# A change to a kernel

A Trainium2 kernel in raw Bass. Each change is traced through the code before it is run; then its result is given, and at the end why.

## The inputs

The reference program's inputs, by name, type and shape:

~~~text
x: float32 [8, 256, 256]
ctx_1024: float32 [8, 256, 256]
g_xattn: float32 [1]
g_ffn: float32 [1]
L0_xattn_Wq: float32 [256, 256]
L0_xattn_Wk: float32 [256, 256]
L0_xattn_Wv: float32 [256, 256]
L0_ffn_clip_x: float32 [1]
L0_ffn_clip_down: float32 [1]
L0_ffn_w_gate: float32 [704, 256]
L0_ffn_w_up: float32 [704, 256]
L0_ffn_w_down: float32 [256, 704]
~~~

## The kernel

This version passes the check below. Parts that the changes do not touch are left out, as marked.

~~~python
from contextlib import ExitStack
import concourse.bass as bass
from concourse import mybir
P = 128
F32 = mybir.dt.float32
BF16 = mybir.dt.bfloat16
I16 = mybir.dt.int16
ALU = mybir.AluOpType
ACT = mybir.ActivationFunctionType
AX = mybir.AxisListType
B, S, D, I = 8, 256, 256, 704
KT = D // P
QT = S // P
NT = B * QT
HALF = B * S // 2
CH = 512
FULL = I // P
REST = I - FULL * P
SLOTS = FULL + 1
STEPS = NT // 2
LAST = B - 1
HQ_BUFS = 3
QMAX = 127.0
LN_EPS = 1e-5
MASKED = -1e30
SCORE_SCALE = float(D) ** -0.5
WARM_AT_START = 10
WARM_BEFORE_MAX = 2
WARM_AT_BARRIER2 = 7
FIRST_SLOTS = 6
SECOND_ACT_SLOTS = 7
THIRD_ACT_SLOTS = 7
def gated_block(nc, x, xc_in, wq_in, wk_in, wvT_in, scalars_in, wgu_in, wd_in, out):
    assert S == 256 and D == 256 and REST == P // 2 and B == 8 and HALF == 2 * CH
    with ExitStack() as stack:
        def sb(name, shape, dt=F32):
            return stack.enter_context(nc.sbuf_tensor(name, shape, dt))
        def sem(name):
            return stack.enter_context(nc.semaphore(name))
        xs = sb("xs", [P, NT, D])
        shared = sb("shared", [P, (2 * FULL + 1) * HALF])
        XC = B * 2 * KT * S
        xc = shared[:, 0:XC].rearrange("p (b n t s) -> p b n t s", b=B, n=2, t=KT)
        wgu = shared[:, XC:XC + SLOTS * 2 * D].rearrange("p (s n d) -> p s n d", s=SLOTS, n=2)
        hid = shared[:].rearrange("p (s n) -> p s n", n=HALF)
        wq_sb = sb("wq_sb", [P, KT, D])
        wk_sb = sb("wk_sb", [P, KT, D])
        wvT = sb("wvT", [P, KT, D])
        wvT_g = sb("wvT_g", [P, KT, D])
        wd = sb("wd", [P, KT, SLOTS * P])
        scalars = sb("scalars", [P, 4])
        tanh_g = sb("tanh_g", [P, 2])
        exp_clip = sb("exp_clip", [P, 2])
        one_exp = sb("one_exp", [P, 2])
        sig_clip = sb("sig_clip", [P, 2])
        clip_scale = sb("clip_scale", [P, 2])
# ... lines 57 to 89 left out
        xmax_all = sb("xmax_all", [P, B - 2 + 2 * QT])
        wmax = sb("wmax", [P, SLOTS, 2])
        wscale = sb("wscale", [P, SLOTS, 2])
        winv = sb("winv", [P, SLOTS, 2])
        wgu_i16 = sb("wgu_i16", [P, 2, 2, D], I16)
        wgu_q = sb("wgu_q", [P, SLOTS, 2, D], BF16)
        wdmax = sb("wdmax", [P, KT])
        wdscale = sb("wdscale", [P, KT])
        wdinv = sb("wdinv", [P, KT])
        wd_i16 = sb("wd_i16", [P, KT, SLOTS * P], I16)
        wd_q = sb("wd_q", [P, KT, SLOTS * P], BF16)
        wguT = sb("wguT", [P, SLOTS, 2, KT, P], BF16)
        wdT = sb("wdT", [P, FULL, D], BF16)
        wdT_rest = sb("wdT_rest", [P, 2, D], BF16)
# ... lines 104 to 106 left out
        act_inv = sb("act_inv", [P, 2])
# ... lines 108 to 115 left out
        out_scale = sb("out_scale", [P, KT])
        hq_i16 = [ints[:, p * (2 * FULL + 1) * P:(p + 1) * (2 * FULL + 1) * P].rearrange("p (s n) -> p s n", n=P)
                  for p in range(HQ_BUFS)]
        hq = [sb(f"hq{p}", [P, 2 * FULL + 1, P], BF16) for p in range(HQ_BUFS)]
        ps = stack.enter_context(nc.psum_tensor("ps", [P, 8, CH], F32))
        U, V0, V1, SC, AT, X2, RB, WT = range(8)
        VB = (V0, V1, WT, V0, V1, WT, V0, V1)
        TB = (U, V0, V1, SC, X2, WT, AT, RB)
        TURN_ORDER = (5, 0, 1, 2, 4, 3, 6, 7)
        def bank(n):
            return ps[:, n, :]
        def bank2(n):
            return ps[:, n, :].rearrange("p (t d) -> p t d", t=2)
        def inverse2(b):
            return rstd2[:, b] if b < LAST - 1 else xfactor[:, B - 2 + QT * (b - B + 2):B - 2 + QT * (b - B + 3)]
        def xn2_rows(b):
            return xn2[:, QT * b:QT * (b + 1), :]
        def turned(b):
            return TURN_ORDER.index(b) + 1
        def ctxT(b):
            return xc[:, b, 0]
        def xT(b):
            return xc[:, b, 1]
        def query_bank(b, f):
            return bank(SC)[:, 0:S] if b == 0 and f == 1 else bank2(U)[:, f, :]
        x1T = xn2[:].rearrange("p t d -> p (t d)").rearrange("p (c t n) -> p c t n", c=STEPS, t=KT)
        X1T_BANKS = (6, 7, 0, 1, 2, 3, 4, 5)
        def down_half(c, t):
            if c in (0, STEPS - 1):
                return ps[:, 6 + t, 0:2 * P]
            return bank2(c - 1)[:, t, :]
# ... lines 147 to 213 left out
        x1_turned = sem("x1_turned")
        x1T_ready = sem("x1T_ready")
        col_max_done = sem("col_max_done")
        clip_diag_done = sem("clip_diag_done")
        max_spread = sem("max_spread")
        act_scale_done = sem("act_scale_done")
        act_inv_done = sem("act_inv_done")
        gu_scale_done = sem("gu_scale_done")
        xq_int_act = sem("xq_int_act")
# ... lines 223 to 232 left out
        out_scale_done = sem("out_scale_done")
        hq_int_act = sem("hq_int_act")
        hq_int_dve = sem("hq_int_dve")
        hq_int_pool = sem("hq_int_pool")
        hq_ready = sem("hq_ready")
        down_done = sem("down_done")
        res_done = sem("res_done")
        stored = sem("stored")
        X_GROUPS = ((0, 1), (1, 2), (2, 4), (4, 6), (6, 8))
        def x_group(b):
            return 0 if b == 0 else 1 if b == 1 else 1 + b // 2
        block = stack.enter_context(nc.Block())
        @block.sync
        def _(sp):
            def load_x(n):
                b0, b1 = X_GROUPS[n]
                sp.dma_start(xs[:, QT * b0:QT * b1, :], x[:, QT * b0:QT * b1, :]).then_inc(x_here[n], 16)
            def load_xc(b):
                sp.dma_start(xc[:, b], xc_in[b]).then_inc(xc_here[b - 2], 16)
            def load_wgu(n):
                sp.dma_start(wgu[:, 2 * n:2 * n + 2], wgu_in[:, 2 * n:2 * n + 2]).then_inc(wgu_here[n], 16)
            sp.dma_start(wk_sb[:], wk_in).then_inc(wk_here, 16)
            sp.dma_start(xT(0), xc_in[0, :, 1]).then_inc(xT_here[0], 16)
            sp.dma_start(ctxT(0), xc_in[0, :, 0]).then_inc(c_here[0], 16)
            load_x(1)
            sp.dma_start(xT(1), xc_in[1, :, 1]).then_inc(xT_here[1], 16)
            sp.dma_start(ctxT(1), xc_in[1, :, 0]).then_inc(c_here[1], 16)
            sp.wait_ge(wv_here, 16)
            load_x(2)
            load_xc(2)
            load_wgu(0)
            load_xc(3)
            load_wgu(1)
            load_x(3)
            load_xc(4)
            sp.dma_start(wd[:], wd_in).then_inc(wd_here, 16)
            load_xc(5)
            load_wgu(2)
            load_x(4)
            load_xc(6)
            load_xc(7)
            for c in range(STEPS - 1):
                sp.wait_ge(res_done, c + 1)
                sp.dma_start(out[:, c], x1T[:, c]).then_inc(stored, 16)
            for t in range(KT):
                sp.wait_ge(res_done, STEPS + t)
                sp.dma_start(out[:, STEPS - 1, t], x1T[:, STEPS - 1, t]).then_inc(stored, 16)
            sp.wait_ge(stored, 16 * (STEPS + 1))
        @block.gpsimd
        def _(pool):
            nc.gpsimd.memset(dense[:], 1.0).then_inc(dense_set, 1)
            nc.gpsimd.memset(ones[:], 1.0).then_inc(ones_set, 1)
            nc.gpsimd.memset(ident[:], 0.0).then_inc(zeroed, 1)
            nc.gpsimd.memset(causal[:], 0.0).then_inc(zeroed, 1)
            nc.gpsimd.memset(minus_half[:], -0.5).then_inc(consts, 1)
            pool.wait_ge(zeroed, 2)
            nc.gpsimd.affine_select(out=ident[:], in_=ident[:], compare_op=ALU.not_equal, fill=1.0, base=0,
                                    pattern=[[-1, P]], channel_multiplier=1).then_inc(consts, 1)
            nc.gpsimd.affine_select(out=causal[:, 0:P], in_=causal[:, 0:P], compare_op=ALU.is_ge, fill=MASKED, base=0,
                                    pattern=[[1, P]], channel_multiplier=-1).then_inc(consts, 1)
            pool.wait_ge(consts, 3)
            nc.gpsimd.tensor_copy(ident_bf[:], ident[:]).then_inc(consts, 1)
            nc.gpsimd.memset(wdT_rest[:], 0.0).then_inc(rest_zeroed, 1)
            nc.gpsimd.memset(xfactor[:], 1.0).then_inc(factors_set, 1)
            def inverse_deviation1(b):
                pool.wait_ge(mv1_done, b + 1)
                nc.gpsimd.tensor_scalar(var1[:, b], mv1[:, b, :, 1], LN_EPS, 1.0, ALU.add, ALU.mult).then_inc(
                    var1_done, 1)
                pool.wait_ge(var1_done, b + 1)
                nc.gpsimd.tensor_tensor(rstd1[:, b], var1[:, b], minus_half[:], ALU.pow).then_inc(rstd1_done, 1)
            def inverse_deviation2(b):
                pool.wait_ge(mv2_done, b + 1 if b < LAST else B + 1)
                nc.gpsimd.tensor_scalar(var2[:, b], mv2[:, b, :, 1], LN_EPS, 1.0, ALU.add, ALU.mult).then_inc(
                    var2_done, 1)
                pool.wait_ge(var2_done, b + 1)
                if b == LAST - 1:
                    pool.wait_ge(factors_set, 1)
                nc.gpsimd.tensor_tensor(inverse2(b), var2[:, b], minus_half[:], ALU.pow).then_inc(rstd2_done, 1)
            def apply2(b):
                nc.gpsimd.tensor_scalar(neg_mean[:, b], mv2[:, b, :, 0], -1.0, 1.0, ALU.mult, ALU.mult).then_inc(
                    neg_mean_done, 1)
                pool.wait_ge(neg_mean_done, b + 1)
                pool.wait_ge(rstd2_done, b + 1)
                for t in range(QT):
                    last = nc.gpsimd.tensor_scalar(xn2[:, QT * b + t, :], xs[:, QT * b + t, :], neg_mean[:, b, t:t + 1],
                                                   rstd2[:, b, t:t + 1], ALU.add, ALU.mult)
                last.then_inc(xn2_ready, 1)
            for b in range(3):
                inverse_deviation1(b)
            pool.wait_ge(tanh_done, 1)
            pool.wait_ge(wv_here, 16)
            nc.gpsimd.tensor_scalar(wvT_g[:].rearrange("p k d -> p (k d)"), wvT[:].rearrange("p k d -> p (k d)"),
                                    tanh_g[:, 0:1], 1.0, ALU.mult, ALU.mult).then_inc(wv_g_ready, 1)
            for b in range(B):
                if 1 <= b < LAST:
                    inverse_deviation2(b - 1)
                    apply2(b - 1)
                if b == LAST - 1:
                    pool.wait_ge(wdint_done, KT)
                    nc.gpsimd.tensor_copy(wd_q[:], wd_i16[:]).then_inc(wd_q_done, 1)
                if b + 3 < B:
                    inverse_deviation1(b + 3)
            for b in (LAST - 1, LAST):
                inverse_deviation2(b)
            for b in (LAST - 1, LAST):
                pool.wait_ge(rstd2_done, b + 1)
                pool.wait_ge(neg_dev_done, QT * (b - LAST + 2))
                for t in range(QT):
                    last = nc.gpsimd.tensor_scalar(xn2[:, QT * b + t, :], neg_dev[:, QT * (b - LAST + 1) + t, :],
                                                   inverse2(b)[:, t:t + 1], -1.0, ALU.mult, ALU.mult)
                last.then_inc(xn2_ready, 1)
            pool.wait_ge(act_inv_done, 1)
            pool.wait_ge(xn2T_ready, 2)
            nc.gpsimd.tensor_scalar(xq_i16[:, :, 2 * CH:3 * CH], xn2T[:], act_inv[:, 0:1], 1.0, ALU.mult,
                                    ALU.mult).then_inc(xq_int_pool, 1)
            pool.wait_ge(act_scale_done, 1)
            nc.gpsimd.tensor_scalar(gu_scale[:].rearrange("p s n -> p (s n)"), wscale[:].rearrange("p s n -> p (s n)"),
                                    act_scale[:, 0:1], 1.0, ALU.mult, ALU.mult).then_inc(gu_scale_done, 1)
            for i in range(FULL):
                pool.wait_ge(silu_done[1], i + 1)
                pool.wait_ge(up_out_done, i + 1)
                nc.gpsimd.tensor_tensor(hid[:, 2 * i + 1, :], up_sb[i % 2][:], silu1[i % 2][:],
                                        ALU.mult).then_inc(hid_done[1], 1)
            pool.wait_ge(act_scale_done, 2)
            nc.gpsimd.tensor_scalar(out_scale[:], wdscale[:], act_scale[:, 1:2], tanh_g[:, 1:2], ALU.mult,
                                    ALU.mult).then_inc(out_scale_done, 1)
            pool.wait_ge(act_inv_done, 2)
            for c in (2, 3):
                pool.wait_ge(hq_ready, c - 1)
                nc.gpsimd.tensor_scalar(hq_i16[c % HQ_BUFS][:, THIRD_ACT_SLOTS:, :],
                                        hid[:, THIRD_ACT_SLOTS:, c * P:(c + 1) * P], act_inv[:, 1:2], 1.0, ALU.mult,
                                        ALU.mult).then_inc(hq_int_pool, 1)
        @block.tensor
        def _(pe):
            def warm_up(products, bk):
                for _ in range(products):
                    nc.tensor.matmul(bank(bk), dense[:, 0:P], dense[:], start=True, stop=True)
            def keep_warm(products, bk):
                for _ in range(products):
                    nc.tensor.matmul(bank(bk)[:, 0:P], ones[:], ones[:], start=True, stop=True)
            def values_tile(b, k):
                weights = wvT_g if b == LAST else wvT
                for e in range(KT):
                    last = nc.tensor.matmul(bank2(VB[b])[:, k, :], ctxT(b)[:, e, k * P:(k + 1) * P], weights[:, e, :],
                                            start=(e == 0), stop=(e == KT - 1))
                return last
            def values(b):
                if b >= 2:
                    pe.wait_ge(xc_here[b - 2], 16)
                if b >= 3:
                    pe.wait_ge(vh_ready, b - 2)
                if b == LAST:
                    pe.wait_ge(wv_g_ready, 1)
                for k in range(QT):
                    last = values_tile(b, k)
                last.then_inc(v_done, 1)
            def project_queries(b):
                if b == 1:
                    pe.wait_ge(xT_here[b], 16)
                else:
                    pe.wait_ge(xc_here[b - 2], 16)
                for f in range(KT):
                    for e in range(KT):
                        last = nc.tensor.matmul(query_bank(b, f), a_sb[:, e, f * P:(f + 1) * P], xT(b)[:, e, :],
                                                start=(e == 0), stop=(e == KT - 1))
                    last.then_inc(u_done, 1)
            def spread_deviation(b):
                pe.wait_ge(rstd1_done, b + 1)
                if b >= 1:
                    pe.wait_ge(rbc_ready, b)
                for t in range(QT):
                    last = nc.tensor.transpose(bank(RB)[:, t * P:(t + 1) * P],
                                               rstd1[:, b, t:t + 1].to_broadcast([P, P]), ident[:])
                last.then_inc(rb_done, 1)
            def scores(b):
                pe.wait_ge(uT_ready, KT * (b + 1))
                for k, (c0, n) in enumerate(((0, S), (S, P))):
                    for f in range(KT):
                        last = nc.tensor.matmul(bank(SC)[:, c0:c0 + n], ctxT(b)[:, f, k * P:(k + 1) * P],
                                                uT[b % 2][:, f, k * P:S], start=(f == 0), stop=(f == KT - 1))
                last.then_inc(scores_done, 1)
            def attend(b):
                p = b % 2
                pe.wait_ge(exp_done, b + 1)
                pe.wait_ge(vh_ready, b + 1)
                if b >= 1:
                    pe.wait_ge(x1_done, b)
                nc.tensor.matmul(bank2(AT)[:, 0, :], probs0[p][:, 0:P], vh[p][:, 0, :], start=True, stop=True)
                nc.tensor.matmul(bank2(AT)[:, 1, :], probs0[p][:, P:S], vh[p][:, 0, :], start=True, stop=False)
                nc.tensor.matmul(bank2(AT)[:, 1, :], probs1[p][:], vh[p][:, 1, :], start=False,
                                 stop=True).then_inc(attn_done, 1)
            def transposes2(b):
                pe.wait_ge(xn2_ready, b + 1)
                for e in range(KT):
                    for t in range(QT):
                        last = nc.tensor.transpose(bank2(TB[b])[:, e, t * P:(t + 1) * P],
                                                   xn2[:, QT * b + t, e * P:(e + 1) * P], ident[:])
                last.then_inc(tr2_done, 1)
            def turn_gate_up(n, bk):
                pe.wait_ge(wgu_q_done, 2 * n + 2)
                view = ps[:, bk, :].bitcast(BF16).rearrange("p (s n k i) -> p s n k i", s=2, n=2, k=KT)
                for s in range(2):
                    for g in range(2):
                        for k in range(KT):
                            last = nc.tensor.transpose(view[:, s, g, k, :],
                                                       wgu_q[:, 2 * n + s, g, k * P:(k + 1) * P], ident_bf[:])
                last.then_inc(wgu_tr, 1)
            def turn_down(n, bk):
                pe.wait_ge(wd_q_done, 1)
                view = ps[:, bk, :].bitcast(BF16)[:, 0:3 * D].rearrange("p (s h) -> p s h", s=3)
                for s in range(3):
                    i0 = (3 * n + s) * P
                    for t in range(KT):
                        last = nc.tensor.transpose(view[:, s, t * P:(t + 1) * P], wd_q[:, t, i0:i0 + P], ident_bf[:])
                last.then_inc(wd_tr, 1)
            def spread_max(n, bk):
                pe.wait_ge(clip_diag_done, 2)
                pe.wait_ge(col_max_done, n + 1)
                nc.tensor.matmul(bank(bk)[:, 0:P], col_max[:, n:n + 1].to_broadcast([P, P]), clip_diag[:, n, :],
                                 start=True, stop=True).then_inc(max_spread, 1)
# ... lines 453 to 526 left out
            def gate_banks_read(half):
                return silu_done[half]
            def up_banks_read(half):
                return hid_done[0] if half == 0 else up_out_done
            def gate_input(half, c, k):
                if half == 0:
                    pe.wait_ge(xq_ready, KT * c + k + 1)
                elif k == 0:
                    pe.wait_ge(xq_ready, 2 * KT + c + 1)
            def hidden(i, half):
                for g, (read, done) in enumerate(((gate_banks_read(half), gate_done[half]),
                                                  (up_banks_read(half), up_done[half]))):
                    if i > 0:
# ... lines 540 to 555 left out
            for c in range(2):
                for g, done in enumerate((gate_done[0], up_done[0])):
                    for half in range(2):
                        rows = slice(half * REST, (half + 1) * REST)
                        for k in range(KT):
                            col = (2 * half + c) * CH
                            last = nc.tensor.matmul(ps[rows, 2 * g + c, :], wguT[:, FULL, g, k, rows],
                                                    xq[:, k, col:col + CH], start=(k == 0), stop=(k == KT - 1))
                    last.then_inc(done, 1)
# ... lines 565 to 567 left out
            def turn_x1(c):
                for t in range(KT):
                    for half in range(2):
                        last = nc.tensor.transpose(bank(X1T_BANKS[c])[:, (2 * t + half) * P:(2 * t + half + 1) * P],
                                                   xs[:, STEPS * half + c, t * P:(t + 1) * P], ident[:])
                last.then_inc(x1_turned, 1)
            pe.wait_ge(up_out_done, FULL)
# ... lines 575 to 577 left out
            turn_x1(2)
            turn_x1(3)
            pe.wait_ge(hid_done[0], FULL + 2)
            turn_x1(4)
            turn_x1(5)
            pe.wait_ge(wdT_ready, 4)
            turn_x1(6)
            turn_x1(7)
            pe.wait_ge(x1T_ready, 2)
            spread_max(1, 7)
            keep_warm(WARM_AT_BARRIER2, 6)
            def down_products(c, t, slots):
                cols = slice(t * P, (t + 1) * P)
                for i in slots:
                    if i < FULL:
                        nc.tensor.matmul(down_half(c, t), wdT[:, i, cols],
                                         hq[c % HQ_BUFS][:, 2 * i:2 * i + 2, :].rearrange("p h n -> p (h n)"),
                                         start=(i == 0), stop=False)
                    else:
                        for half in range(2):
                            last = nc.tensor.matmul(down_half(c, t)[:, half * P:(half + 1) * P],
                                                    wdT_rest[:, half, cols], hq[c % HQ_BUFS][:, 2 * FULL, :],
                                                    start=False, stop=(half == 1))
                        last.then_inc(down_done, 1)
            first = FIRST_SLOTS // 2
            for part, slots in enumerate((range(0, first), range(first, SLOTS))):
                pe.wait_ge(hq_ready, part + 1)
                for t in range(KT):
                    down_products(0, t, slots)
            for c in range(1, STEPS):
                pe.wait_ge(hq_ready, c + 2)
                if c < STEPS - 1:
                    pe.wait_ge(x1T_ready, c + 2)
                else:
                    pe.wait_ge(res_done, 1)
                for t in range(KT):
                    down_products(c, t, range(SLOTS))
        @block.scalar
        def _(act):
            act.dma_start(wq_sb[:], wq_in).then_inc(wq_here, 16)
            act.dma_start(xs[:, 0:QT, :], x[:, 0:QT, :]).then_inc(x_here[0], 16)
            act.dma_start(wvT[:], wvT_in).then_inc(wv_here, 16)
            act.dma_start(scalars[:], scalars_in).then_inc(scalars_here, 16)
            def deviation_out(b):
                act.wait_ge(rb_done, b + 1)
                nc.scalar.copy(r_bc[b % 2][:], bank(RB)[:, 0:S]).then_inc(rbc_ready, 1)
            def exponentials(b):
                p = b % 2
                act.wait_ge(max_done, b + 1)
                first = nc.scalar.activation(probs0[p][:], neg_scores[p][:, 0:S], ACT.Exp, bias=neg_max[:, b, 0:1], scale=-1.0,
                                     accum_out=row_sum[:, b, 0:1])
                if b == LAST:
                    first.then_inc(exp_done, 1)
                    act.wait_ge(max_done, b + 2)
                nc.scalar.activation(probs1[p][:], neg_scores[p][:, S:S + P], ACT.Exp, bias=neg_max[:, b, 1:2],
                                     scale=-1.0, accum_out=row_sum[:, b, 1:2]).then_inc(exp_done, 1)
            def values_out(b):
                act.wait_ge(v_done, b + 1)
                act.wait_ge(inv_sum_done, b + 1)
                for k in range(QT):
                    if b == LAST and k == 1:
                        act.wait_ge(inv_sum_done, b + 2)
                    last = nc.scalar.activation(vh[b % 2][:, k, :], bank2(VB[b])[:, k, :], ACT.Copy,
                                                scale=inv_sum[:, b, k:k + 1])
                    if b == LAST and k == 0:
                        last.then_inc(vh_ready, 1)
                last.then_inc(vh_ready, 1)
            def quantise_weights(s):
                p = s % 2
                act.wait_ge(winv_done, s // 2 + 1)
                for g in range(2):
                    last = nc.scalar.activation(wgu_i16[:, p, g, :], wgu[:, s, g, :], ACT.Copy,
                                                scale=winv[:, s, g:g + 1])
                last.then_inc(wint_done, 1)
                act.wait_ge(wint_done, s + 1)
                nc.scalar.copy(wgu_q[:, s].rearrange("p n d -> p (n d)"),
                               wgu_i16[:, p].rearrange("p n d -> p (n d)")).then_inc(wgu_q_done, 1)
            def quantise_down_weights(t):
                act.wait_ge(wdinv_done, 1)
                nc.scalar.activation(wd_i16[:, t, :], wd[:, t, :], ACT.Copy, scale=wdinv[:, t:t + 1]).then_inc(
                    wdint_done, 1)
            def wguT_out(n, bk):
                act.wait_ge(wgu_tr, n + 1)
                nc.scalar.copy(wguT[:, 2 * n:2 * n + 2].rearrange("p s n k i -> p (s n k i)"),
                               ps[:, bk, :].bitcast(BF16)).then_inc(wguT_ready, 1)
            def wdT_out():
                act.wait_ge(wd_tr, 1)
                nc.scalar.copy(wdT[:, 0:3, :].rearrange("p s h -> p (s h)"),
                               ps[:, 4, :].bitcast(BF16)[:, 0:3 * D]).then_inc(wdT_ready, 1)
                act.wait_ge(wd_tr, 2)
                nc.scalar.copy(wdT[:, 3:5, :].rearrange("p s h -> p (s h)"),
                               ps[:, 5, :].bitcast(BF16)[:, 0:2 * D]).then_inc(wdT_ready, 1)
                act.wait_ge(rest_zeroed, 1)
                for half in range(2):
                    rows = slice(half * REST, (half + 1) * REST)
                    nc.scalar.copy(wdT_rest[rows, half, :],
                                   ps[rows, 5, :].bitcast(BF16)[:, 2 * D:3 * D]).then_inc(wdT_ready, 1)
            def x1T_out(c):
                act.wait_ge(x1_turned, c + 1)
                nc.scalar.copy(x1T[:, c].rearrange("p t n -> p (t n)"), bank(X1T_BANKS[c])).then_inc(x1T_ready, 1)
            for e, bk in enumerate((X2, AT)):
                act.wait_ge(a_mm, e + 1)
# ... lines 680 to 685 left out
            for b in range(LAST - 1):
# ... lines 687 to 691 left out
                elif b <= 4:
                    quantise_weights(b + 1)
                else:
                    quantise_down_weights(0)
                if b == 1:
# ... lines 697 to 707 left out
            for t in range(QT):
                nc.scalar.activation(neg_dev[:, t, :], xs[:, NT - 2 * QT + t, :], ACT.Identity,
                                     bias=mv2[:, LAST - 1, t, 0:1], scale=-1.0).then_inc(neg_dev_done, 1)
            for t, bk in enumerate((RB, SC)):
                act.wait_ge(mv2_done, LAST + t + 1)
                nc.scalar.activation(neg_dev[:, QT + t, :], bank(bk)[:, 0:D], ACT.Identity, bias=mv2[:, LAST, t, 0:1],
                                     scale=-1.0).then_inc(neg_dev_done, 1)
            for t, bk in enumerate((RB, SC)):
                nc.scalar.copy(xs[:, NT - QT + t, :], bank(bk)[:, 0:D]).then_inc(x1_out, 1)
            for n, b in enumerate((4, 5)):
                act.wait_ge(tr2_done, turned(b))
                nc.scalar.copy(xn2T[:, :, n * S:(n + 1) * S], bank2(TB[b])).then_inc(xn2T_ready, 1)
            act.wait_ge(act_inv_done, 1)
            for b in (1, 3, 6, 7):
                act.wait_ge(tr2_done, turned(b))
                nc.scalar.activation(xq_i16[:, :, b * S:(b + 1) * S], bank2(TB[b]), ACT.Copy,
                                     scale=act_inv[:, 0:1]).then_inc(xq_int_act, 1)
            def silu_unit(i, half, p):
                act.wait_ge(gate_done[half], i + 1)
                if half == 0 and i > 0:
                    act.wait_ge(hid_done[0], i)
                if half == 1 and i > 1:
                    act.wait_ge(hid_done[1], i - 1)
                dst = silu0 if half == 0 else silu1[p]
                nc.scalar.activation(dst[:], ps[:, 4 * half:4 * half + 2, :].rearrange("p c n -> p (c n)"),
                                     ACT.Silu, scale=gu_scale[:, i, 0:1]).then_inc(silu_done[half], 1)
            def up_out(i, p):
                act.wait_ge(up_done[1], i + 1)
                nc.scalar.activation(up_sb[p][:], ps[:, 6:8, :].rearrange("p c n -> p (c n)"), ACT.Copy,
                                     scale=gu_scale[:, i, 1:2]).then_inc(up_out_done, 1)
            act.wait_ge(gu_scale_done, 1)
            act.wait_ge(silu_loaded, 1)
            for i in range(FULL):
                silu_unit(i, 0, i % 2)
                silu_unit(i, 1, i % 2)
                up_out(i, i % 2)
            act.wait_ge(hid_done[0], FULL)
            for c in range(2):
                act.wait_ge(gate_done[0], FULL + c + 1)
                nc.scalar.activation(silu0[:, c * CH:(c + 1) * CH], bank(c), ACT.Silu,
                                     scale=gu_scale[:, FULL, 0:1]).then_inc(silu_done[0], 1)
            wdT_out()
            for c in range(STEPS - 2):
                x1T_out(c)
            act.wait_ge(act_inv_done, 2)
            def hidden_ints(c, s0, s1):
                nc.scalar.activation(hq_i16[c % HQ_BUFS][:, s0:s1, :], hid[:, s0:s1, c * P:(c + 1) * P], ACT.Copy,
                                     scale=act_inv[:, 1:2]).then_inc(hq_int_act, 1)
            hidden_ints(0, 0, 3)
            hidden_ints(0, FIRST_SLOTS, FIRST_SLOTS + 3)
            hidden_ints(1, 0, SECOND_ACT_SLOTS)
            hidden_ints(2, 0, THIRD_ACT_SLOTS)
            for c in (STEPS - 2, STEPS - 1):
                x1T_out(c)
            for c in range(HQ_BUFS, STEPS):
                act.wait_ge(hq_ready, c - 1)
                hidden_ints(c, 0, THIRD_ACT_SLOTS if c == HQ_BUFS else 2 * FULL + 1)
        @block.vector
        def _(dve):
            def stats1(b):
                dve.wait_ge(x_here[x_group(b)], 16)
                for t in range(QT):
                    last = nc.vector.bn_stats(bn1[:, b, t, :], xs[:, QT * b + t, :])
                last.then_inc(bn1_done, 1)
            def variance1(b):
                dve.wait_ge(bn1_done, b + 1)
                for t in range(QT):
                    last = nc.vector.bn_aggr(mv1[:, b, t, :], bn1[:, b, t, :])
                last.then_inc(mv1_done, 1)
            def scale_queries(b, f):
                dve.wait_ge(u_done, KT * b + f + 1)
                dve.wait_ge(rbc_ready, b + 1)
                nc.vector.tensor_tensor(uT[b % 2][:, f, :], query_bank(b, f), r_bc[b % 2][:],
                                        ALU.mult).then_inc(uT_ready, 1)
            def scale_queries_whole(b):
                dve.wait_ge(u_done, KT * (b + 1))
                dve.wait_ge(rbc_ready, b + 1)
                nc.vector.tensor_tensor(uT[b % 2][:], bank2(U), r_bc[b % 2][:].unsqueeze(1).to_broadcast([P, KT, S]),
                                        ALU.mult).then_inc(uT_ready, KT)
            def row_max(b):
                dve.wait_ge(scores_done, b + 1)
                for k, (c0, n) in enumerate(((0, S), (S, P))):
                    last = nc.vector.tensor_tensor_reduce(neg_scores[b % 2][:, c0:c0 + n], bank(SC)[:, c0:c0 + n],
                                                          causal[:, 0:n], -1.0, -MASKED, ALU.add, ALU.min,
                                                          accum_out=neg_max[:, b, k:k + 1])
                    if b == LAST and k == 0:
                        last.then_inc(max_done, 1)
                last.then_inc(max_done, 1)
            def invert_sum(b):
                dve.wait_ge(exp_done, b + 1)
                nc.vector.reciprocal(inv_sum[:, b], row_sum[:, b]).then_inc(inv_sum_done, 1)
            def residual(b):
                dve.wait_ge(attn_done, b + 1)
                rows = xs[:, QT * b:QT * (b + 1), :].rearrange("p t d -> p (t d)")
                nc.vector.scalar_tensor_tensor(out=rows, in0=bank(AT), scalar=tanh_g[:, 0:1], in1=rows, op0=ALU.mult,
                                               op1=ALU.add).then_inc(x1_done, 1)
            def stats2(b):
                dve.wait_ge(x1_done, b + 1)
                for t in range(QT):
                    last = nc.vector.bn_stats(bn2[:, b, t, :], xs[:, QT * b + t, :])
                last.then_inc(bn2_done, 1)
            def variance2(b):
                dve.wait_ge(bn2_done, b + 1)
                for t in range(QT):
                    last = nc.vector.bn_aggr(mv2[:, b, t, :], bn2[:, b, t, :])
                last.then_inc(mv2_done, 1)
            def largest2(b):
                dve.wait_ge(xn2_ready, b + 1)
                nc.vector.tensor_reduce(xmax[:, b:b + 1], xn2_rows(b).rearrange("p t d -> p (t d)"), AX.X, ALU.max,
                                        apply_absolute_value=True).then_inc(xmax_done, 1)
            def weight_max(n):
                dve.wait_ge(wgu_here[n], 16)
                nc.vector.tensor_reduce(wmax[:, 2 * n:2 * n + 2, :].rearrange("p s n -> p (s n)"),
                                        wgu[:, 2 * n:2 * n + 2].rearrange("p s n d -> p (s n) d"), AX.X, ALU.max,
                                        apply_absolute_value=True).then_inc(wmax_done, 1)
            def weight_scale(n):
                dve.wait_ge(wmax_done, n + 1)
                nc.vector.tensor_scalar(wscale[:, 2 * n:2 * n + 2], wmax[:, 2 * n:2 * n + 2], 1.0 / QMAX, None,
                                        ALU.mult).then_inc(wscale_done, 1)
                dve.wait_ge(wscale_done, n + 1)
                nc.vector.reciprocal(winv[:, 2 * n:2 * n + 2], wscale[:, 2 * n:2 * n + 2]).then_inc(winv_done, 1)
# ... lines 829 to 836 left out
            def down_weight_max(t):
                if t == 0:
                    dve.wait_ge(wd_here, 16)
                nc.vector.tensor_reduce(wdmax[:, t:t + 1], wd[:, t, :], AX.X, ALU.max,
                                        apply_absolute_value=True).then_inc(wdmax_done, 1)
            def down_weight_scale():
                dve.wait_ge(wdmax_done, KT)
                nc.vector.tensor_scalar(wdscale[:], wdmax[:], 1.0 / QMAX, None, ALU.mult).then_inc(wdscale_done, KT)
                dve.wait_ge(wdscale_done, KT)
                nc.vector.reciprocal(wdinv[:], wdscale[:]).then_inc(wdinv_done, 1)
            def clip_scales():
                dve.wait_ge(exp_clip_done, 1)
                nc.vector.tensor_scalar(one_exp[:], exp_clip[:], 1.0, None, ALU.add).then_inc(clip_step, 1)
                dve.wait_ge(clip_step, 1)
                nc.vector.reciprocal(sig_clip[:], one_exp[:]).then_inc(clip_step, 1)
                dve.wait_ge(clip_step, 2)
                nc.vector.tensor_scalar(clip_scale[:], sig_clip[:], 1.0 / QMAX, None, ALU.mult).then_inc(clip_step, 1)
                dve.wait_ge(clip_step, 3)
                dve.wait_ge(consts, 2)
                for n in range(2):
                    nc.vector.tensor_scalar(clip_diag[:, n, :], ident[:], clip_scale[:, n:n + 1], None,
                                            ALU.mult).then_inc(clip_diag_done, 1)
            for b in range(2):
                stats1(b)
# ... lines 861 to 864 left out
            for b in range(LAST):
# ... lines 866 to 891 left out
                if b == LAST - 1:
                    dve.wait_ge(wgu_tr, 3)
                    nc.vector.tensor_copy(wguT[:, 4:6].rearrange("p s n k i -> p (s n k i)"),
                                          ps[:, X2, :].bitcast(BF16)).then_inc(wguT_last, 1)
                if b >= 2:
                    largest2(b - 2)
# ... lines 898 to 915 left out
            dve.wait_ge(rstd2_done, B)
            nc.vector.tensor_tensor_reduce(xmax_all[:], xmax[:], xfactor[:], 1.0, 0.0, ALU.mult, ALU.max,
                                           accum_out=col_max[:, 0:1]).then_inc(col_max_done, 1)
            def global_scale(n, bk):
                dve.wait_ge(max_spread, n + 1)
                nc.vector.tensor_reduce(act_scale[:, n:n + 1], bank(bk)[:, 0:P], AX.X, ALU.max).then_inc(
                    act_scale_done, 1)
                dve.wait_ge(act_scale_done, n + 1)
                nc.vector.reciprocal(act_inv[:, n:n + 1], act_scale[:, n:n + 1]).then_inc(act_inv_done, 1)
            global_scale(0, RB)
            def input_ints(b):
                dve.wait_ge(tr2_done, turned(b))
                nc.vector.tensor_scalar(xq_i16[:, :, b * S:(b + 1) * S], bank2(TB[b]), act_inv[:, 0:1], None,
                                        ALU.mult).then_inc(xq_int_dve, 1)
            def input_clip(k, c):
                cols = (slice(None), k, slice(c * CH, (c + 1) * CH))
                nc.vector.tensor_scalar(xq[cols], xq_i16[cols], QMAX, -QMAX - 1, ALU.min, ALU.max).then_inc(
                    xq_ready, 1)
            dve.wait_ge(act_inv_done, 1)
            for b in (0, 2):
                input_ints(b)
# ... lines 937 to 945 left out
            def product(i):
                dve.wait_ge(up_done[0], i + 1)
                dve.wait_ge(silu_done[0], i + 1)
                nc.vector.scalar_tensor_tensor(
                    out=hid[:, 2 * i, :], in0=ps[:, 2:4, :].rearrange("p c n -> p (c n)"),
                    scalar=gu_scale[:, i, 1:2], in1=silu0[:], op0=ALU.mult, op1=ALU.mult).then_inc(hid_done[0], 1)
            def largest_hidden(n, first, count):
                nc.vector.tensor_reduce(hmax[:, n:n + 1],
                                        hid[:, first:first + count, :].rearrange("p s n -> p (s n)"), AX.X, ALU.max,
                                        apply_absolute_value=True).then_inc(hmax_done, 1)
            dve.wait_ge(gu_scale_done, 1)
# ... lines 957 to 960 left out
                product(i)
                dve.wait_ge(hid_done[1], i)
                dve.wait_ge(hid_done[0], i + 1)
                largest_hidden(i, 2 * i - 1, 2)
            for c in range(2):
                cols = slice(c * CH, (c + 1) * CH)
                dve.wait_ge(up_done[0], FULL + c + 1)
                dve.wait_ge(silu_done[0], FULL + c + 1)
                nc.vector.scalar_tensor_tensor(out=hid[:, 2 * FULL, cols], in0=bank(2 + c),
                                               scalar=gu_scale[:, FULL, 1:2], in1=silu0[:, cols], op0=ALU.mult,
                                               op1=ALU.mult).then_inc(hid_done[0], 1)
            dve.wait_ge(hid_done[1], FULL)
            dve.wait_ge(hid_done[0], FULL + 2)
            largest_hidden(FULL, 2 * FULL - 1, 2)
            dve.wait_ge(hmax_done, FULL + 1)
            nc.vector.tensor_reduce(col_max[:, 1:2], hmax[:], AX.X, ALU.max).then_inc(col_max_done, 1)
            global_scale(1, 7)
            dve.wait_ge(act_inv_done, 2)
            def hidden_ints(c, s0, s1):
                nc.vector.tensor_scalar(hq_i16[c % HQ_BUFS][:, s0:s1, :], hid[:, s0:s1, c * P:(c + 1) * P],
                                        act_inv[:, 1:2], None, ALU.mult).then_inc(hq_int_dve, 1)
            def hidden_clip(c, s0, s1):
                nc.vector.tensor_scalar(hq[c % HQ_BUFS][:, s0:s1, :], hq_i16[c % HQ_BUFS][:, s0:s1, :], QMAX, -QMAX - 1,
                                        ALU.min, ALU.max).then_inc(hq_ready, 1)
            def finish(c, t):
                return nc.vector.scalar_tensor_tensor(out=x1T[:, c, t, :], in0=down_half(c, t),
                                                      scalar=out_scale[:, t:t + 1], in1=x1T[:, c, t, :], op0=ALU.mult,
                                                      op1=ALU.add)
            def finish_step(c):
                dve.wait_ge(down_done, KT * (c + 1))
                dve.wait_ge(x1T_ready, c + 1)
                for t in range(KT):
                    last = finish(c, t)
                last.then_inc(res_done, 1)
            hidden_ints(0, 3, FIRST_SLOTS)
            hidden_ints(0, FIRST_SLOTS + 3, 2 * FULL + 1)
            dve.wait_ge(hq_int_dve, 1)
            dve.wait_ge(hq_int_act, 1)
            hidden_clip(0, 0, FIRST_SLOTS)
            hidden_ints(1, SECOND_ACT_SLOTS, 2 * FULL + 1)
            dve.wait_ge(hq_int_dve, 2)
            dve.wait_ge(hq_int_act, 2)
            hidden_clip(0, FIRST_SLOTS, 2 * FULL + 1)
            dve.wait_ge(hq_int_dve, 3)
            dve.wait_ge(hq_int_act, 3)
            hidden_clip(1, 0, 2 * FULL + 1)
            dve.wait_ge(out_scale_done, 1)
            for c in range(2, STEPS):
                dve.wait_ge(hq_int_act, c + 2)
                if c <= HQ_BUFS:
                    dve.wait_ge(hq_int_pool, c - 1)
                if c >= HQ_BUFS:
                    dve.wait_ge(down_done, KT * (c - HQ_BUFS + 1))
                hidden_clip(c, 0, 2 * FULL + 1)
                finish_step(c - 2)
            finish_step(STEPS - 2)
            dve.wait_ge(x1T_ready, STEPS)
            for t in range(KT):
                dve.wait_ge(down_done, KT * (STEPS - 1) + t + 1)
                finish(STEPS - 1, t).then_inc(res_done, 1)
def kernel(**inputs):
    import numpy as np
    import concourse.bacc as bacc
    from concourse.bass_utils import run_bass_kernel_spmd
    given = {name: np.ascontiguousarray(value) for name, value in inputs.items()}
    def turned(a):
        return a.transpose(0, 2, 1).reshape(B, KT, P, S).transpose(0, 2, 1, 3)
    def by_rows(a):
        return a.reshape(KT, P, D).transpose(1, 0, 2)
    def slots(a):
        rest = a[FULL * P:I]
        return np.concatenate([a[0:FULL * P], rest, rest]).reshape(SLOTS, P, D).transpose(1, 0, 2)
    down = given["L0_ffn_w_down"].reshape(KT, P, I).transpose(1, 0, 2)
    scalars = np.concatenate([given[name].reshape(1) for name in
                              ("g_xattn", "g_ffn", "L0_ffn_clip_x", "L0_ffn_clip_down")])
    arrays = {
        "x": given["x"].reshape(NT, P, D).transpose(1, 0, 2),
        "xc": np.stack([turned(given["ctx_1024"]), turned(given["x"])], axis=2),
        "wq": by_rows(given["L0_xattn_Wq"]),
        "wk": by_rows(given["L0_xattn_Wk"]),
        "wvT": by_rows(given["L0_xattn_Wv"].T),
        "scalars": np.broadcast_to(scalars, (P, 4)),
        "wgu": np.stack([slots(given["L0_ffn_w_gate"]), slots(given["L0_ffn_w_up"])], axis=2),
        "wd": np.concatenate([down, down[:, :, FULL * P:I]], axis=2),
    }
    arrays = {f"in_{name}": np.ascontiguousarray(a) for name, a in arrays.items()}
    nc = bacc.Bacc("TRN2", target_bir_lowering=False, num_devices=1)
    args = [nc.dram_tensor(name, a.shape, mybir.dt.from_np(a.dtype), kind="ExternalInput").ap()
            for name, a in arrays.items()]
    out = nc.dram_tensor("out_0", (P, STEPS, 2, D), F32, kind="ExternalOutput").ap()
    gated_block(nc, *args, out)
    r = run_bass_kernel_spmd(nc, [arrays], core_ids=[0])
    packed = np.asarray(r.results[0]["out_0"])
    packed = packed.reshape(P, STEPS, KT, 2, P).transpose(3, 1, 4, 2, 0)
    return np.ascontiguousarray(packed).reshape(np.shape(inputs["x"]))
~~~

## The check

Each version is built for the chip and then run in the instruction-level simulator with its race detector on. The run must end, and the outputs must be finite and agree with the reference within bounds. A version can fail by a data race, a semaphore race, a deadlock, NaN or inf, wrong values, a read of memory that it has not written, or a refusal by the build. The simulator fills memory that was never written with NaN and refuses most reads of bytes that still belong to an earlier tile. The race detector takes semaphore waits and drains, with what follows from them, as order. Queue order serves between TensorE's matmuls and transposes, except in the row-tile case below; on another engine it does not order a compute instruction's write after an earlier compute instruction's read, whatever the distance. It also counts as data races, when nothing orders them, two engines on one PSUM bank and 32-partition quadrant, reads included; two matmuls from different row tiles of one tiling mode into one bank and quadrant; and two Pool instructions in which different Q7 cores both read or both write the same 16 partitions, the cores being counted from each operand's start partition. A wait on an engine's compute instruction covers its earlier compute instructions. Most reads of SBUF or PSUM bytes last written under another tensor's name are refused, padding included.

## Change 1, to the kernel above

~~~diff
--- before.py
+++ after.py
@@ -27,9 +27,8 @@
 WARM_AT_START = 10
 WARM_BEFORE_MAX = 2
 WARM_AT_BARRIER2 = 7
-FIRST_SLOTS = 6
 SECOND_ACT_SLOTS = 7
-THIRD_ACT_SLOTS = 7
+LATER_ACT_SLOTS = 8
 def gated_block(nc, x, xc_in, wq_in, wk_in, wvT_in, scalars_in, wgu_in, wd_in, out):
     assert S == 256 and D == 256 and REST == P // 2 and B == 8 and HALF == 2 * CH
     with ExitStack() as stack:
@@ -271,13 +270,13 @@
             load_x(4)
             load_xc(6)
             load_xc(7)
-            for c in range(STEPS - 1):
-                sp.wait_ge(res_done, c + 1)
-                sp.dma_start(out[:, c], x1T[:, c]).then_inc(stored, 16)
+            for n, (c0, c1) in enumerate(((0, 1), (1, 3), (3, 5), (5, 6), (6, 7))):
+                sp.wait_ge(res_done, n + 1)
+                sp.dma_start(out[:, c0:c1], x1T[:, c0:c1]).then_inc(stored, 16)
             for t in range(KT):
-                sp.wait_ge(res_done, STEPS + t)
+                sp.wait_ge(res_done, 6 + t)
                 sp.dma_start(out[:, STEPS - 1, t], x1T[:, STEPS - 1, t]).then_inc(stored, 16)
-            sp.wait_ge(stored, 16 * (STEPS + 1))
+            sp.wait_ge(stored, 16 * 7)
         @block.gpsimd
         def _(pool):
             nc.gpsimd.memset(dense[:], 1.0).then_inc(dense_set, 1)
@@ -353,15 +352,18 @@
                 pool.wait_ge(up_out_done, i + 1)
                 nc.gpsimd.tensor_tensor(hid[:, 2 * i + 1, :], up_sb[i % 2][:], silu1[i % 2][:],
                                         ALU.mult).then_inc(hid_done[1], 1)
+            def hidden_ints(c, s0):
+                nc.gpsimd.tensor_scalar(hq_i16[c % HQ_BUFS][:, s0:, :], hid[:, s0:, c * P:(c + 1) * P],
+                                        act_inv[:, 1:2], 1.0, ALU.mult, ALU.mult).then_inc(hq_int_pool, 1)
+            pool.wait_ge(act_inv_done, 2)
+            hidden_ints(1, SECOND_ACT_SLOTS)
             pool.wait_ge(act_scale_done, 2)
             nc.gpsimd.tensor_scalar(out_scale[:], wdscale[:], act_scale[:, 1:2], tanh_g[:, 1:2], ALU.mult,
                                     ALU.mult).then_inc(out_scale_done, 1)
-            pool.wait_ge(act_inv_done, 2)
-            for c in (2, 3):
-                pool.wait_ge(hq_ready, c - 1)
-                nc.gpsimd.tensor_scalar(hq_i16[c % HQ_BUFS][:, THIRD_ACT_SLOTS:, :],
-                                        hid[:, THIRD_ACT_SLOTS:, c * P:(c + 1) * P], act_inv[:, 1:2], 1.0, ALU.mult,
-                                        ALU.mult).then_inc(hq_int_pool, 1)
+            for c in range(2, STEPS):
+                if c >= HQ_BUFS:
+                    pool.wait_ge(hq_ready, c)
+                hidden_ints(c, LATER_ACT_SLOTS)
         @block.tensor
         def _(pe):
             def warm_up(products, bk):
@@ -599,13 +601,12 @@
                                                     wdT_rest[:, half, cols], hq[c % HQ_BUFS][:, 2 * FULL, :],
                                                     start=False, stop=(half == 1))
                         last.then_inc(down_done, 1)
-            first = FIRST_SLOTS // 2
-            for part, slots in enumerate((range(0, first), range(first, SLOTS))):
+            for part, slots in enumerate(((0, 1), (2, 3), (4, 5))):
                 pe.wait_ge(hq_ready, part + 1)
                 for t in range(KT):
                     down_products(0, t, slots)
             for c in range(1, STEPS):
-                pe.wait_ge(hq_ready, c + 2)
+                pe.wait_ge(hq_ready, c + 3)
                 if c < STEPS - 1:
                     pe.wait_ge(x1T_ready, c + 2)
                 else:
@@ -753,15 +754,15 @@
             def hidden_ints(c, s0, s1):
                 nc.scalar.activation(hq_i16[c % HQ_BUFS][:, s0:s1, :], hid[:, s0:s1, c * P:(c + 1) * P], ACT.Copy,
                                      scale=act_inv[:, 1:2]).then_inc(hq_int_act, 1)
-            hidden_ints(0, 0, 3)
-            hidden_ints(0, FIRST_SLOTS, FIRST_SLOTS + 3)
+            hidden_ints(0, 0, 2)
+            hidden_ints(0, 4, 8)
             hidden_ints(1, 0, SECOND_ACT_SLOTS)
-            hidden_ints(2, 0, THIRD_ACT_SLOTS)
-            for c in (STEPS - 2, STEPS - 1):
-                x1T_out(c)
-            for c in range(HQ_BUFS, STEPS):
-                act.wait_ge(hq_ready, c - 1)
-                hidden_ints(c, 0, THIRD_ACT_SLOTS if c == HQ_BUFS else 2 * FULL + 1)
+            for c in range(2, STEPS):
+                if c >= HQ_BUFS:
+                    act.wait_ge(hq_ready, c)
+                hidden_ints(c, 0, LATER_ACT_SLOTS)
+                if c in (4, 5):
+                    x1T_out(c + 2)
         @block.vector
         def _(dve):
             def stats1(b):
@@ -982,6 +983,12 @@
             def hidden_clip(c, s0, s1):
                 nc.vector.tensor_scalar(hq[c % HQ_BUFS][:, s0:s1, :], hq_i16[c % HQ_BUFS][:, s0:s1, :], QMAX, -QMAX - 1,
                                         ALU.min, ALU.max).then_inc(hq_ready, 1)
+            def clip_whole(c):
+                dve.wait_ge(hq_int_act, c + 2)
+                dve.wait_ge(hq_int_pool, c)
+                if c >= HQ_BUFS:
+                    dve.wait_ge(down_done, KT * (c - HQ_BUFS + 1))
+                hidden_clip(c, 0, 2 * FULL + 1)
             def finish(c, t):
                 return nc.vector.scalar_tensor_tensor(out=x1T[:, c, t, :], in0=down_half(c, t),
                                                       scalar=out_scale[:, t:t + 1], in1=x1T[:, c, t, :], op0=ALU.mult,
@@ -992,28 +999,38 @@
                 for t in range(KT):
                     last = finish(c, t)
                 last.then_inc(res_done, 1)
-            hidden_ints(0, 3, FIRST_SLOTS)
-            hidden_ints(0, FIRST_SLOTS + 3, 2 * FULL + 1)
+            def finish_pair(c, t):
+                dve.wait_ge(down_done, KT * (c + 1) + t + 1)
+                dve.wait_ge(x1T_ready, c + 2)
+                both = nc.vector.scalar_tensor_tensor(out=x1T[:, c:c + 2, t, :], in0=ps[:, c - 1:c + 1, t * S:(t + 1) * S],
+                                                      scalar=out_scale[:, t:t + 1], in1=x1T[:, c:c + 2, t, :],
+                                                      op0=ALU.mult, op1=ALU.add)
+                if t == KT - 1:
+                    both.then_inc(res_done, 1)
+            hidden_ints(0, 2, 4)
             dve.wait_ge(hq_int_dve, 1)
             dve.wait_ge(hq_int_act, 1)
-            hidden_clip(0, 0, FIRST_SLOTS)
-            hidden_ints(1, SECOND_ACT_SLOTS, 2 * FULL + 1)
+            hidden_clip(0, 0, 4)
+            hidden_ints(0, 8, 2 * FULL + 1)
+            dve.wait_ge(hq_int_act, 2)
+            hidden_clip(0, 4, 8)
             dve.wait_ge(hq_int_dve, 2)
-            dve.wait_ge(hq_int_act, 2)
-            hidden_clip(0, FIRST_SLOTS, 2 * FULL + 1)
-            dve.wait_ge(hq_int_dve, 3)
-            dve.wait_ge(hq_int_act, 3)
-            hidden_clip(1, 0, 2 * FULL + 1)
+            hidden_clip(0, 8, 2 * FULL + 1)
+            clip_whole(1)
+            clip_whole(2)
             dve.wait_ge(out_scale_done, 1)
-            for c in range(2, STEPS):
-                dve.wait_ge(hq_int_act, c + 2)
-                if c <= HQ_BUFS:
-                    dve.wait_ge(hq_int_pool, c - 1)
-                if c >= HQ_BUFS:
-                    dve.wait_ge(down_done, KT * (c - HQ_BUFS + 1))
-                hidden_clip(c, 0, 2 * FULL + 1)
-                finish_step(c - 2)
-            finish_step(STEPS - 2)
+            finish_step(0)
+            clip_whole(3)
+            clip_whole(4)
+            finish_pair(1, 0)
+            clip_whole(5)
+            finish_pair(1, 1)
+            clip_whole(6)
+            finish_pair(3, 0)
+            clip_whole(7)
+            finish_pair(3, 1)
+            finish_step(5)
+            finish_step(6)
             dve.wait_ge(x1T_ready, STEPS)
             for t in range(KT):
                 dve.wait_ge(down_done, KT * (STEPS - 1) + t + 1)
~~~

### Trace

1. Hunks in order.
 - Constants: `FIRST_SLOTS` and `THIRD_ACT_SLOTS` go; `LATER_ACT_SLOTS = 8` comes.
 - SP: stores of `x1T` grouped as (0,1), (1,3), (3,5), (5,6), (6,7), then two halves of step 7; waits on `res_done`, final wait `stored` 112.
 - Pool: `hidden_ints` for c=1 from slot 7, then c=2..7 from slot 8; `out_scale` moves after the first of these; increments `hq_int_pool`.
 - PE: step 0 in three parts of two slots; steps 1..7 wait `hq_ready` at c+3.
 - ACT: step 0 slots 0..1 and 4..7, step 1 slots 0..6, steps 2..7 slots 0..7; `x1T_out(6)` and `x1T_out(7)` are interleaved.
 - DVE: `clip_whole`, `finish_pair` on two PSUM banks, and a new order of the tail.

2. `hq_ready`: who raises it to what? `hidden_clip(0, 0, 4)` gives 1, `hidden_clip(0, 4, 8)` 2, `hidden_clip(0, 8, 11)` 3, `clip_whole(1)` 4, and `clip_whole(c)` c+3. PE part 0 (weight slots 0,1) reads `hq` slots 0..3 after 1; part 1 reads 4..7 after 2; part 2 (slots 4,5) reads 8,9 and slot 10 after 3. Step 1 waits 4, step 4 waits 7, step 7 waits 10. All agree.

3. Integer semaphores. ACT: (0,0..1)→1, (0,4..7)→2, step 1→3, step 2→4, step 7→9; `dve.wait_ge(hq_int_act, c + 2)` matches. Pool: step 1→1, step 7→7; `dve.wait_ge(hq_int_pool, c)` matches. DVE: slots 2..3→1, slots 8..10→2, each waited before its clip. The slots tile exactly: step 0 is 0-1 ACT, 2-3 DVE, 4-7 ACT, 8-10 DVE; step 1 is 0-6 ACT, 7-10 Pool; later steps are 0-7 ACT, 8-10 Pool. Each semaphore has one incrementing engine, so no wait can be met by different increments.

4. Is a buffer overwritten early? `hq_i16[0]` for c=3 is written by ACT and Pool after `hq_ready` 3, that is after step 0's last clip. c=4 waits 4, the clip of step 1; c=7 waits 7, the clip of step 4. `hq[c % 3]`: `clip_whole(3)` waits `down_done` 2 (step 0 consumed), c=5 waits 6, c=7 waits 10. Each bound fits. Pool's new first write into `hq_i16[1]` waits `act_inv_done` 2, raised by DVE after its earlier work; the declaration of `ints` is left out. Pool operands all start at partition 0, so the Q7 cores keep their own partitions.

5. Can the new order stop? After `clip_whole(2)` and `finish_step(0)`, DVE reaches `clip_whole(4)`, which needs `down_done` 4: PE step 1 needs `hq_ready` 4 and `x1T_ready` 3, both given already. `finish_pair(1, 0)` needs 5: step 2 needs `hq_ready` 5 and `x1T_ready` 4, given. `clip_whole(6)` needs `down_done` 8, step 3, on `hq_ready` 6 from `clip_whole(3)`. `finish_pair(3, 0)` needs 9, step 4, on `hq_ready` 7 and `x1T_ready` 6. Step 5 needs `x1T_ready` 7, from `x1T_out(6)` after ACT's `hidden_ints(4)`, which needs only `hq_ready` 4. Step 6 needs `x1T_ready` 8, likewise from ACT after `hidden_ints(5)`. Step 7 needs `res_done` 1. The chain moves to the end.

6. Stores. `res_done`: `finish_step(0)` 1, `finish_pair(1, 1)` 2, `finish_pair(3, 1)` 3, `finish_step(5)` 4, `finish_step(6)` 5, last halves 6 and 7. SP waits 1, 2, 3, 4, 5, then 6 and 7. The increment of a pair sits on t=1, and a wait on it covers DVE's earlier t=0. Seven DMAs give `stored` 112. That closes.

7. Operands of `finish_pair`: `in0=ps[:, c - 1:c + 1, t * S:(t + 1) * S]` is [128,2,256] fp32, and `x1T[:, c:c + 2, t, :]` has the same shape in SBUF. There is one PSUM tensor input, and the Trainium skill's page "Advanced Engine Details and Errata" says one instruction may read several PSUM banks. For c=1, banks 0 and 1 hold steps 1 and 2, as `down_half(c, t)` is `bank2(c - 1)[:, t, :]`. The values addressed are right.

8. Does the wait of `finish_pair` keep PE off those banks? `dve.wait_ge(down_done, KT * (c + 1) + t + 1)` with c=1, t=0 waits 5. PE raises `down_done` once per (step, t): step 0 gives 1,2; step 1 gives 3,4; step 2 gives 5 after t=0 and 6 after t=1. At 5, `down_products(2, 1, ...)` is still to come, and it writes `bank2(1)[:, 1, :]`, columns 256..511 of bank 1. `finish_pair(1, 0)` reads columns 0..255 of banks 0 and 1. Different columns, but the same bank and all four quadrants.

9. Could another edge order them? PE's loop `for t in range(KT): down_products(c, t, range(SLOTS))` has no wait between t=0 and t=1, so PE does not wait for the read. On DVE, the earlier `clip_whole(4)` waits `down_done` 4, less than 5; the `x1T_ready` 3 wait concerns ACT's copies, which follow PE's earlier transposes. `down_done` 6 is first waited in `clip_whole(5)`, after this read. So the matmuls of (2,1) and the read in `finish_pair(1, 0)` have no order. The "PSUM — Partial Sum Buffer" page says a TensorE write and a VectorE access on one bank × quadrant collide even at disjoint columns, and the hardware does not arbitrate.

10. The same for c=3: `finish_pair(3, 0)` waits 9, step 4 t=0, and reads banks 2 and 3, while PE goes on to (4,1) in bank 3, with only `down_done` 8 waited earlier. It repeats. `finish_pair(1, 1)` waits 6 and `finish_pair(3, 1)` waits 10, when both banks are finished; later steps use other banks. The last step's per-t wait is harmless, as step 7's halves lie in banks 6 and 7 separately.

11. Remaining reads: `finish_step(0)` uses banks 6 and 7 after `down_done` 2, and step 7 waits `res_done` 1. `finish_step(5)` and `finish_step(6)` wait 12 and 14, whole banks. These close.

12. Weighing: counts, reuse, stores and progress all hold. The fault is `finish_pair(1, 0)` reading bank 1 while TensorE may still write its other half, with `finish_pair(3, 0)` the second instance. No semaphore separates them on any schedule, so the race detector should report a PSUM bank conflict between VectorE and TensorE. The forecast is a data race.

Verdict before the run: it fails with a data race (chance of passing: 5 in 100).

### Result

The version failed with a data race.

~~~text
PsumBankConflict: PSUM bank conflict (core 0): DVE READ(ps) and the earlier PE WRITE(ps) both use PSUM bank 1, partitions 0-31, and nothing orders them: the earlier instruction is PE instruction #401 and engine DVE is only synchronized with PE instructions through #394.
Prior Instruction I-796 :  PE Matmult out=[dt.float32@ps_set+896:[[4096, 128], [1, 128]]] in=[dt.bfloat16@hq2_set+1280:[[1408, 128], [1, 128]], dt.bfloat16@wdT_rest_set+384:[[512, 128], [1, 128]]] start_tensor_calc=False stop_tensor_calc=True tile_size=(128, 128) tile_position=(0, 0)  update:S[down_done]++1
Current Instruction I-1460 : DVE TensorScalarPtr wait:S[x1T_ready]>=3 out=[dt.float32@xn2_set+512:[[4096, 128], [512, 2], [1, 256]]] in=[dt.float32@ps_set:[[4096, 128], [512, 2], [1, 256]], dt.float32@out_scale_set:[[2, 128], [1, 1]], dt.float32@xn2_set+512:[[4096, 128], [512, 2], [1, 256]]] op0=AluOpType.mult reverse0=False op1=AluOpType.add reverse1=False apply_transpose=False is_tensor_scalar_addr=False is_scalar_tensor_tensor=True is_tensor_tensor_scan=False negate_second_output=False 
~~~

## Trying a fix

Step 8 found it. `ps_set+896` is bank 1, column 384: PE #401, last product of (2,1). DVE I-1460, with `x1T_ready` 3, is `finish_pair(1, 0)`, synchronized only through #394, seven products earlier: (2,0), `down_done` 5. Both calls per pair must wait for the second step's final count.

~~~diff
--- before.py
+++ after.py
@@ -1001,5 +1001,5 @@
                 last.then_inc(res_done, 1)
             def finish_pair(c, t):
-                dve.wait_ge(down_done, KT * (c + 1) + t + 1)
+                dve.wait_ge(down_done, KT * (c + 2))
                 dve.wait_ge(x1T_ready, c + 2)
                 both = nc.vector.scalar_tensor_tensor(out=x1T[:, c:c + 2, t, :], in0=ps[:, c - 1:c + 1, t * S:(t + 1) * S],
~~~

The pairs now wait for `down_done` 6 and 10, after every product in their banks, which later steps leave alone. The new risk is a deadlock. Step 2 needs `hq_ready` 5 and step 4 needs 7, both given by `clip_whole(2)` and `clip_whole(4)` before the pair that waits; `x1T_ready` 4 and 6 come from ACT without those pairs. A hidden second fault in left-out lines, such as the layout of `ints`, remains possible but seems unlikely. Chance of passing: 92 in 100.

The patched version passed the check.

The pass confirms that waits of 6 and 10 remove the bank conflict in both pairs and that the chain still moves; the patched version was not run on a chip. The patch cures the fault. It gives up the overlap of each pair's t=0 read with the second step's t=1 products, and keeps the pairing and the rest of the change. The t=1 calls already waited for 6 and 10.

## Why change 1 failed

The check's printed rule counts one bank and 32-partition quadrant, whatever the columns. Before the change, `finish_step` waited for `KT * (c + 1)`, both halves of its step, before reading either. A chip would be harmed too, if the two overlap in time: the PSUM page measures a TensorE write against a VectorE read in one bank and quadrant, at the same bytes or at disjoint columns, as a `PSUM_COLLISION` with mostly wrong data read.

On a chip. Not run on a chip here.

The trace in hindsight. The forecast was right. Steps 8 and 9 decided it. Step 4 left the declaration of `ints` open because it is left out; the patched version's pass settles that doubt for the simulator. Step 10's second instance, `finish_pair(3, 0)`, is not in the message, which names only the first; the patched version mends it by the same line. The pass also bears out the counts, reuse, stores and progress of steps 2 to 6, which the repair leaves unchanged but for two waits of step 5, where 5 and 9 become 6 and 10.

To carry over. When a VectorE read of PSUM is regrouped to start after part of a bank's matmuls, check that every access by another engine to that bank and quadrant, whatever its columns, is ordered either before the read or after it.
